# A change to a kernel

A Trainium2 kernel in Tile for eight cores. Each change is traced through the code before it is run; then its result is given, and at the end why.

## The inputs

From the reference program:

~~~python
kernel_name = 'mk_flamingo_gated_d1_seqx_r8_f94d82'
~~~

The reference program's inputs, by name, type and shape, before any split over the cores:

~~~text
x: bfloat16 [64, 128, 128]
ctx_1024: bfloat16 [64, 77, 128]
g_xattn: bfloat16 [1]
g_ffn: bfloat16 [1]
L0_xattn_Wk: bfloat16 [128, 128]
L0_xattn_Wq: bfloat16 [128, 128]
L0_xattn_Wv: bfloat16 [128, 128]
L0_ffn_sim_matrix: bfloat16 [128, 16]
L0_ffn_gates: bfloat16 [16]
L0_ffn_q_proj: bfloat16 [16, 128, 128]
L0_ffn_k_proj: bfloat16 [16, 128, 128]
L0_ffn_v_proj: bfloat16 [16, 128, 128]
L0_ffn_o_proj: bfloat16 [16, 128, 128]
~~~

## The kernel

This version passes the check below. Lines that stand in the diff are not repeated here, as marked.

~~~python
import concourse.bass as bass
from concourse import mybir
from contextlib import ExitStack
from concourse.masks import make_identity
from concourse.libnrt import PhysicalAddress, logical_to_physical_core_id
from concourse.replica_groups import get_dma_mask_from_physical
BF = mybir.dt.bfloat16
F32 = mybir.dt.float32
ALU = mybir.AluOpType
ACTF = mybir.ActivationFunctionType
# ... lines 11 to 26 stand in the diff
def kernel(tc, ins, outs):
# ... lines 28 to 33 stand in the diff
        keep = es.enter_context(tc.sbuf_pool(name="keep", bufs=1))
        dr = es.enter_context(tc.tile_pool(name="dram", bufs=1, space=bass.MemoryType.DRAM))
        psm = es.enter_context(tc.psum_pool(name="psm", bufs=5))
# ... lines 37 to 204 stand in the diff
            n = len(bs)
            b0 = bs[0]
            R = range(n)
            psS = small([128, n, CTX], F32, f"psS{p}")
            for i in R:
# ... lines 210 to 322 stand in the diff
            n = len(GROUPS[p])
# ... lines 324 to 341 stand in the diff
            d = state[p]
            n = len(GROUPS[p])
            R = range(n)
            qk = d["qk"]
            psS = small([128, n, 128], F32, f"psS2{p}")
            for i in R:
# ... lines 348 to 393 stand in the diff
            bs = GROUPS[p]
            for arm in tc.SwitchCoreId([ET.Pool, ET.SP], n=128):
                rank = arm.logical % 8
                home = arm.logical - rank
                if rank == 0:
                    if not entry:
                        cc.wait_entry_barrier(synchronizes=[r[:] for r in recv])
                    tot = 0
                    for r in range(1, 8):
# ... lines 403 to 410 stand in the diff
                    dst = PhysicalAddress.from_phys(logical_to_physical_core_id(home, arm.node_id_4), node_id=arm.node_id_4)
                    m = get_dma_mask_from_physical(arm.pa.phys, dst.phys)
                    cc.remote_dma(recv[p][:, rank, :], ob[:].rearrange("t i c -> t (i c)"), remote_sem=cc.sems[p],
                                  pid=dst.pnc, routing_id=dst.rid, dma_engine_mask=m)
            entry.append(p)
        def run(main, *rest):
            for _ in main:
                for g_ in rest:
                    next(g_, None)
        def chain(*gs):
            for g_ in gs:
                for _ in g_:
                    yield
        def drain(*gs):
# ... lines 425 to 437 stand in the diff
        run(chain(qkv(3), oproj(1)), attn(2), F[4], F[4])
        drain(F[4])
        send(0)
        send(1)
        run(chain(qkv(4), oproj(2)), attn(3))
        send(2)
        A4 = attn(4)
        run(oproj(3), A4, A4)
        drain(A4)
        send(3)
        drain(oproj(4))
        send(4)
~~~

## The check

Each version is built for the chip and then run in the instruction-level simulator with its race detector on. The run must end, and the outputs must be finite and agree with the reference within bounds. A version can fail by a data race, a semaphore race, a deadlock, NaN or inf, wrong values, a read of memory that it has not written, or a refusal by the build. The simulator fills memory that was never written with NaN and refuses most reads of bytes that still belong to an earlier tile. Tile gives a tile its slot at its first write; tiles of one tag take their slots in the order in which the code first writes them, while other ready work may be reordered; a deadlock over slots is found when the kernel is built.

## Change 1, to the kernel above

~~~diff
--- before.py
+++ after.py
@@ -11,16 +11,16 @@
 AX = mybir.AxisListType
 ET = mybir.EngineType
 NB = 8
-T = 128
 C = 128
 E = 16
+EP = 8
 CTX = 77
 EPS = 1e-5
 LN2 = 0.6931471805599453
 RS = 1.0 / (128.0 ** 0.5)
 GROUPS = [[0], [1, 2], [3, 4], [5, 6], [7]]
 NG = len(GROUPS)
-WAITS = 8
+VIA_PE = (0, 1)
 def input_shard_spec():
     ax = ("core_a", "core_b", "hbm")
     return {"x": (ax, None, None), "ctx_1024": (ax, None, None)}
@@ -28,6 +28,7 @@
     nc = tc.nc
     out = outs[0]
     x, ctx = ins["x"], ins["ctx_1024"]
+    V_, A_, P_ = nc.vector, nc.scalar, nc.gpsimd
     with ExitStack() as es:
         cp = es.enter_context(tc.sbuf_pool(name="const", bufs=1))
         sb = es.enter_context(tc.sbuf_pool(name="work", bufs=3))
@@ -37,168 +38,99 @@
         pbg = es.enter_context(tc.psum_pool(name="pbg", bufs=1))
         def small(shape, dt, name):
             return psm.tile(shape, dt, name=name, tag="sm")
-        nc.scalar.preload_act_table_set("natural_log_exp_and_others")
-        ident = cp.tile([128, 128], BF, name="ident")
-        make_identity(nc, ident[:])
-        onesf = cp.tile([128, 128], F32, name="onesf")
-        nc.vector.memset(onesf[:], 1.0)
-        lb = cp.tile([128, 1], F32, name="lb")
-        nc.vector.memset(lb[:], 20.0 * LN2)
-        lb12 = cp.tile([128, 1], F32, name="lb12")
-        nc.vector.memset(lb12[:], 12.0 * LN2)
-        xs0 = cp.tile([128, 1, C], BF, name="xs0")
-        xs1 = cp.tile([128, NB - 1, C], BF, name="xs1")
-        cx = cp.tile([CTX, NB, C], BF, name="cx")
-        wq = cp.tile([128, 128], BF, name="wq")
-        wk = cp.tile([128, 128], BF, name="wk")
-        wv = cp.tile([128, 128], BF, name="wv")
-        sim = cp.tile([128, E], BF, name="sim")
-        gts = cp.tile([128, E], BF, name="gts")
-        gx = cp.tile([128, 1], BF, name="gx")
-        gf = cp.tile([128, 1], BF, name="gf")
-        wts = {n: [cp.tile([128, E // 2, 128], BF, name=f"W{n}{i}") for i in range(2)] for n in "qkvo"}
+        def const(shape, dt, name):
+            return cp.tile(shape, dt, name=name)
+        recv = [keep.tile([128, 8, len(gr) * C], BF, name=f"recv{p}") for p, gr in enumerate(GROUPS)]
+        cc = es.enter_context(tc.collective(replica_groups=[list(range(8))], shared_outs=[r[:] for r in recv], sems=NG))
+        xs0 = const([128, 1, C], BF, "xs0")
+        xs1 = const([128, NB - 1, C], BF, "xs1")
+        cx0 = const([CTX, 1, C], BF, "cx0")
+        cx1 = const([CTX, NB - 1, C], BF, "cx1")
+        wq = const([128, 128], BF, "wq")
+        wk = const([128, 128], BF, "wk")
+        wv = const([128, 128], BF, "wv")
+        sim = const([64, 2, E], BF, "sim")
+        gts = const([128, E], BF, "gts")
+        gx = const([128, 1], BF, "gx")
+        gf = const([128, 1], BF, "gf")
+        wts = {n: [const([128, EP // 2, 2, 128], BF, f"W{n}{i}") for i in range(2)] for n in "qkvo"}
         def xs(b):
             return xs0[:, 0, :] if b == 0 else xs1[:, b - 1, :]
-        xr = x.rearrange("b t c -> t b c")
-        nc.sync.dma_start(out=xs0[:], in_=xr[:, 0:1, :])
-        nc.scalar.dma_start(out=wk[:], in_=ins["L0_xattn_Wk"][:, :])
-        nc.sync.dma_start(out=cx[:], in_=ctx.rearrange("b p c -> p b c"))
-        nc.scalar.dma_start(out=wq[:], in_=ins["L0_xattn_Wq"][:, :])
-        nc.sync.dma_start(out=wv[:], in_=ins["L0_xattn_Wv"][:, :])
-        nc.gpsimd.dma_start(out=gx[:], in_=ins["g_xattn"][:].partition_broadcast(128))
-        nc.gpsimd.dma_start(out=sim[:], in_=ins["L0_ffn_sim_matrix"][:, :])
-        nc.gpsimd.dma_start(out=gts[:], in_=ins["L0_ffn_gates"][:].partition_broadcast(128))
-        nc.gpsimd.dma_start(out=gf[:], in_=ins["g_ffn"][:].partition_broadcast(128))
-        nc.sync.dma_start(out=xs1[:], in_=xr[:, 1:NB, :])
-        for i in range(2):
-            for n_ in "qkv":
-                nc.sync.dma_start(out=wts[n_][i][:], in_=ins[f"L0_ffn_{n_}_proj"][i * 8:i * 8 + 8, :, :].rearrange("e c h -> c e h"))
-        for i in range(2):
-            nc.sync.dma_start(out=wts["o"][i][:], in_=ins["L0_ffn_o_proj"][i * 8:i * 8 + 8, :, :].rearrange("e c h -> c e h"))
-        def wt(n_, e):
-            return wts[n_][e // 8][:, e % 8, :]
-        Sel = cp.tile([128, 4, 128], BF, name="Sel")
-        nc.gpsimd.memset(Sel[:], 0.0)
-        for g_ in range(4):
-            s_ = Sel[32 * g_:32 * g_ + 32]
-            nc.gpsimd.affine_select(out=s_, in_=s_, compare_op=ALU.not_equal, fill=1.0, base=-4 * g_,
-                                    pattern=[[-1, 4], [0, 128]], channel_multiplier=1)
-        recv = [keep.tile([128, 8, len(gr) * C], BF, name=f"recv{p}") for p, gr in enumerate(GROUPS)]
-        cc = es.enter_context(tc.collective(replica_groups=[list(range(8))], shared_outs=[r[:] for r in recv], sems=NG))
-        mv1 = cp.tile([128, NB, 2], F32, name="mv1")
-        rs1 = cp.tile([128, NB], F32, name="rs1")
+        def cx(b):
+            return cx0[:, 0, :] if b == 0 else cx1[:, b - 1, :]
+        def wt(n_, ep, j):
+            return wts[n_][ep // 4][:, ep % 4, j, :]
+        ident = const([128, 128], BF, "ident")
+        ones = const([64, 64], F32, "ones")
+        lb = const([128, 1], F32, "lb")
+        lb12 = const([128, 1], F32, "lb12")
+        Sel = const([128, 2, 2, 64], BF, "Sel")
+        mv1 = const([128, NB, 2], F32, "mv1")
+        rs1 = const([128, NB], F32, "rs1")
         xc = [keep.tile([128, C], F32, name=f"xc{b}") for b in range(NB)]
-        def stats1(lo, hi, eng):
+        rq = const([128, 6], F32, "rq")
+        rqm = const([128, 2], F32, "rqm")
+        wqc = const([128, 128], BF, "wqc")
+        AT = const([128, 128], BF, "AT")
+        vm6 = const([128, 6], F32, "vm6")
+        vm = const([128, 2], F32, "vm")
+        wvE = const([128, C + 1], BF, "wvE")
+        sn = const([64, 2, E], BF, "sn")
+        sg = const([128, E], F32, "sg")
+        sq = const([64, 2, E], F32, "sq")
+        rn = const([64, E], F32, "rn")
+        tgx = const([128, 1], F32, "tgx")
+        tgf = const([128, 1], F32, "tgf")
+        xT, cT, G, V = {}, {}, {}, {}
+        def stats1(lo, hi):
             for b in range(lo, hi):
                 st = sb.tile([128, 6], F32, name=f"st1_{b}", tag="st1")
-                nc.vector.bn_stats(out=st[:], in_=xs(b))
-                nc.vector.bn_aggr(out=mv1[:, b, :], in_=st[:])
-                nc.gpsimd.tensor_scalar(out=xc[b][:], in0=xs(b), scalar1=mv1[:, b, 0:1], scalar2=None, op0=ALU.subtract)
+                V_.bn_stats(out=st[:], in_=xs(b))
+                V_.bn_aggr(out=mv1[:, b, :], in_=st[:])
+                P_.tensor_scalar(out=xc[b][:], in0=xs(b), scalar1=mv1[:, b, 0:1], scalar2=None, op0=ALU.subtract)
+        def scale1(lo, hi):
             r = rs1[:, lo:hi]
-            nc.vector.tensor_scalar(out=r, in0=mv1[:, lo:hi, 1], scalar1=EPS, scalar2=128.0, op0=ALU.add, op1=ALU.mult)
-            nc.scalar.activation(out=r, in_=r, func=ACTF.Ln)
-            nc.scalar.activation(out=r, in_=r, func=ACTF.Exp, scale=-0.5)
-        xT = {}
-        def transpose_x(bs, name):
+            V_.tensor_scalar(out=r, in0=mv1[:, lo:hi, 1], scalar1=EPS, scalar2=128.0, op0=ALU.add, op1=ALU.mult)
+            A_.activation(out=r, in_=r, func=ACTF.Ln)
+            A_.activation(out=r, in_=r, func=ACTF.Exp, scale=-0.5)
+        def tr_x(bs, name):
             ps = small([128, len(bs), 128], BF, "psX" + name)
             for i, b in enumerate(bs):
                 nc.tensor.transpose(out=ps[:, i, :], in_=xs(b), identity=ident[:])
-            t_ = cp.tile([128, len(bs), 128], BF, name="xT" + name)
-            nc.scalar.copy(out=t_[:], in_=ps[:])
+            t_ = const([128, len(bs), 128], BF, "xT" + name)
+            A_.copy(out=t_[:], in_=ps[:])
             for i, b in enumerate(bs):
                 xT[b] = t_[:, i, :]
-        cT, G, V = {}, {}, {}
-        def transpose_ctx(bs, name):
+        def tr_ctx(bs, name):
             ps = small([128, len(bs), CTX + 1], BF, "psC" + name)
             for i, b in enumerate(bs):
-                nc.tensor.transpose(out=ps[:, i, 0:CTX], in_=cx[:, b, :], identity=ident[0:CTX, 0:CTX])
-            t_ = cp.tile([128, len(bs), CTX], BF, name="cT" + name)
-            nc.scalar.copy(out=t_[:], in_=ps[:, :, 0:CTX])
+                nc.tensor.transpose(out=ps[:, i, 0:CTX], in_=cx(b), identity=ident[0:CTX, 0:CTX])
+            t_ = const([128, len(bs), CTX], BF, "cT" + name)
+            A_.copy(out=t_[:], in_=ps[:, :, 0:CTX])
             for i, b in enumerate(bs):
                 cT[b] = t_[:, i, :]
             return t_
-        def keys(t_, bs, name):
-            g = cp.tile([128, len(bs), CTX], BF, name="G" + name)
-            for lo in range(0, len(bs), 4):
-                n = min(4, len(bs) - lo)
-                ps = small([128, n, CTX], F32, f"psG{name}{lo}")
-                nc.tensor.matmul(ps[:], lhsT=AT[:], rhs=t_[:, lo:lo + n, :], start=True, stop=True)
-                nc.scalar.copy(out=g[:, lo:lo + n, :], in_=ps[:])
-            for i, b in enumerate(bs):
-                G[b] = g[:, i, :]
+        def keys(t_, bs, lo, hi, name):
+            n = hi - lo
+            g = const([128, n, CTX], BF, "G" + name)
+            ps = small([128, n, CTX], F32, f"psG{name}")
+            nc.tensor.matmul(ps[:], lhsT=AT[:], rhs=t_[:, lo:hi, :], start=True, stop=True)
+            A_.copy(out=g[:], in_=ps[:])
+            for i in range(n):
+                G[bs[lo + i]] = g[:, i, :]
         def values(bs, name):
             ps = small([CTX, len(bs), C + 1], F32, "psV" + name)
             for i, b in enumerate(bs):
                 nc.tensor.matmul(ps[:, i, :], lhsT=cT[b], rhs=wvE[:], start=True, stop=True)
-            v = cp.tile([CTX, len(bs), C + 1], BF, name="V" + name)
-            nc.scalar.mul(out=v[:], in_=ps[:], mul=tgx[0:CTX, 0:1])
+            v = const([CTX, len(bs), C + 1], BF, "V" + name)
+            A_.mul(out=v[:], in_=ps[:], mul=tgx[0:CTX, 0:1])
             for i, b in enumerate(bs):
                 V[b] = v[:, i, :]
-        stats1(0, 1, None)
-        transpose_x([0], "0")
-        rq = cp.tile([128, 6], F32, name="rq")
-        rqm = cp.tile([128, 2], F32, name="rqm")
-        nc.vector.bn_stats(out=rq[:], in_=wq[:])
-        nc.vector.bn_aggr(out=rqm[:], in_=rq[:])
-        wqc = cp.tile([128, 128], BF, name="wqc")
-        nc.vector.tensor_scalar(out=wqc[:], in0=wq[:], scalar1=rqm[:, 0:1], scalar2=None, op0=ALU.subtract)
-        psA = small([128, 128], F32, "psA")
-        nc.tensor.matmul(psA[:], lhsT=wk[:], rhs=wqc[:], start=True, stop=True)
-        AT = cp.tile([128, 128], BF, name="AT")
-        nc.vector.tensor_copy(out=AT[:], in_=psA[:])
-        t0 = transpose_ctx([0], "0")
-        keys(t0, [0], "0")
-        def tanh(src, name):
-            t_ = cp.tile([128, 1], F32, name=name)
-            nc.scalar.activation(out=t_[:], in_=src[:], func=ACTF.Exp, scale=2.0)
-            nc.vector.tensor_scalar(out=t_[:], in0=t_[:], scalar1=1.0, scalar2=None, op0=ALU.add)
-            nc.vector.reciprocal(out=t_[:], in_=t_[:])
-            nc.vector.tensor_scalar(out=t_[:], in0=t_[:], scalar1=-2.0, scalar2=1.0, op0=ALU.mult, op1=ALU.add)
-            return t_
-        tgx = tanh(gx, "tgx")
-        psW = small([128, 128], BF, "psW")
-        nc.tensor.transpose(out=psW[:], in_=wv[:], identity=ident[:])
-        vm6 = cp.tile([128, 6], F32, name="vm6")
-        vm = cp.tile([128, 2], F32, name="vm")
-        nc.vector.bn_stats(out=vm6[:], in_=psW[:])
-        nc.vector.bn_aggr(out=vm[:], in_=vm6[:])
-        wvE = cp.tile([128, C + 1], BF, name="wvE")
-        nc.vector.tensor_scalar(out=wvE[:, 0:C], in0=psW[:], scalar1=vm[:, 0:1], scalar2=None, op0=ALU.subtract)
-        nc.vector.tensor_copy(out=wvE[:, C:C + 1], in_=vm[:, 0:1])
-        values([0], "0")
+        def tanh_tail(t_):
+            V_.tensor_scalar(out=t_[:], in0=t_[:], scalar1=1.0, scalar2=None, op0=ALU.add)
+            V_.reciprocal(out=t_[:], in_=t_[:])
+            V_.tensor_scalar(out=t_[:], in0=t_[:], scalar1=-2.0, scalar2=1.0, op0=ALU.mult, op1=ALU.add)
         state = [dict() for _ in range(NG)]
-        def setup_rest():
-            transpose_x(list(range(1, 5)), "1")
-            t1 = transpose_ctx(list(range(1, NB)), "1")
-            stats1(1, NB, None)
-            yield
-            keys(t1, list(range(1, NB)), "1")
-            yield
-            values([1, 2], "1")
-            transpose_x(list(range(5, NB)), "2")
-            yield
-            values([3, 4], "2")
-            yield
-            values([5, 6], "3")
-            values([7], "4")
-            yield
-        sn = cp.tile([128, E], BF, name="sn")
-        sg = cp.tile([128, E], F32, name="sg")
-        tgf = []
-        def setup_router():
-            sq = cp.tile([128, E], F32, name="sq")
-            nc.vector.tensor_tensor(out=sq[:], in0=sim[:], in1=sim[:], op=ALU.mult)
-            psN = small([128, E], F32, "psN")
-            nc.tensor.matmul(psN[:], lhsT=onesf[:], rhs=sq[:], start=True, stop=True)
-            rn = cp.tile([128, E], F32, name="rn")
-            nc.vector.tensor_scalar(out=rn[:], in0=psN[:], scalar1=1e-24, scalar2=None, op0=ALU.max)
-            nc.scalar.activation(out=rn[:], in_=rn[:], func=ACTF.Ln, scale=2.0 ** 24)
-            nc.scalar.activation(out=rn[:], in_=rn[:], func=ACTF.Exp, scale=-0.5, bias=lb12[:, 0:1])
-            nc.vector.scalar_tensor_tensor(out=sn[:], in0=sim[:], scalar=RS, in1=rn[:], op0=ALU.mult, op1=ALU.mult)
-            nc.scalar.activation(out=sg[:], in_=gts[:], func=ACTF.Exp, scale=-1.0)
-            nc.vector.tensor_scalar(out=sg[:], in0=sg[:], scalar1=1.0, scalar2=None, op0=ALU.add)
-            nc.vector.reciprocal(out=sg[:], in_=sg[:])
-            tgf.append(tanh(gf, "tgf"))
         def front(p):
             d = state[p]
             bs = GROUPS[p]
@@ -210,113 +142,127 @@
                 nc.tensor.matmul(psS[:, i, :], lhsT=xT[bs[i]], rhs=G[bs[i]], start=True, stop=True)
             yield
             nb = sb.tile([128, n], F32, name=f"nb{p}", tag="nb")
-            nc.vector.tensor_reduce(out=nb[:], in_=psS[:], axis=AX.X, op=ALU.max, negate=True)
-            nc.vector.tensor_tensor(out=nb[:], in0=nb[:], in1=rs1[:, b0:b0 + n], op=ALU.mult)
+            V_.tensor_reduce(out=nb[:], in_=psS[:], axis=AX.X, op=ALU.max, negate=True)
+            V_.tensor_tensor(out=nb[:], in0=nb[:], in1=rs1[:, b0:b0 + n], op=ALU.mult)
             yield
             P = sb.tile([128, n, CTX], BF, name=f"P{p}", tag="P")
             al = sb.tile([128, n], F32, name=f"al{p}", tag="al")
             for i in R:
-                nc.scalar.activation(out=P[:, i, :], in_=psS[:, i, :], func=ACTF.Exp, scale=rs1[:, b0 + i:b0 + i + 1], bias=nb[:, i:i + 1], accum_out=al[:, i:i + 1])
+                A_.activation(out=P[:, i, :], in_=psS[:, i, :], func=ACTF.Exp, scale=rs1[:, b0 + i:b0 + i + 1], bias=nb[:, i:i + 1], accum_out=al[:, i:i + 1])
             yield
             psP = small([CTX, n, 128], BF, f"psP{p}")
             for i in R:
                 nc.tensor.transpose(out=psP[:, i, :], in_=P[:, i, :], identity=ident[:])
-            nc.vector.reciprocal(out=al[:], in_=al[:])
+            V_.reciprocal(out=al[:], in_=al[:])
             yield
             PT = sb.tile([CTX, n, 128], BF, name=f"PT{p}", tag="PT")
-            nc.scalar.copy(out=PT[:], in_=psP[:])
+            A_.copy(out=PT[:], in_=psP[:])
             yield
             psAt = small([128, n, C + 1], F32, f"psAt{p}")
             for i in R:
                 nc.tensor.matmul(psAt[:, i, :], lhsT=PT[:, i, :], rhs=V[bs[i]], start=True, stop=True)
             yield
             x1c = keep.tile([128, n, C], BF, name=f"x1c{p}")
-            m1 = sb.tile([128, n], F32, name=f"m1_{p}", tag="m1_")
-            for i in R:
-                nc.vector.scalar_tensor_tensor(out=x1c[:, i, :], in0=psAt[:, i, 0:C], scalar=al[:, i:i + 1], in1=xc[bs[i]][:], op0=ALU.mult, op1=ALU.add)
-            yield
-            nc.vector.tensor_tensor(out=m1[:], in0=psAt[:, :, C], in1=al[:], op=ALU.mult)
-            nc.vector.tensor_tensor(out=m1[:], in0=m1[:], in1=mv1[:, b0:b0 + n, 0], op=ALU.add)
-            psH = small([128, n, 128], BF, f"psH{p}")
-            for i in R:
-                nc.tensor.transpose(out=psH[:, i, :], in_=x1c[:, i, :], identity=ident[:])
+            for i in R:
+                V_.scalar_tensor_tensor(out=x1c[:, i, :], in0=psAt[:, i, 0:C], scalar=al[:, i:i + 1], in1=xc[bs[i]][:], op0=ALU.mult, op1=ALU.add)
+            yield
+            psH = small([128, 2, n, 128], BF, f"psH{p}")
+            for i in R:
+                for j in range(2):
+                    nc.tensor.transpose(out=psH[:, j, i, :], in_=x1c[:, i, :].rearrange("t (r j) -> t j r", j=2)[:, j:j + 1, :].to_broadcast([128, 2, 64]), identity=ident[:])
             ssq = sb.tile([128, n], F32, name=f"ssq{p}", tag="ssq")
             junk = sb.tile([128, n, C], BF, name=f"junk{p}", tag="junk")
             for i in R:
-                nc.scalar.activation(out=junk[:, i, :], in_=x1c[:, i, :], func=ACTF.Square, accum_out=ssq[:, i:i + 1])
-            yield
-            hT = sb.tile([128, n, 128], BF, name=f"hT{p}", tag="hT")
-            nc.vector.tensor_copy(out=hT[:], in_=psH[:])
-            yield
-            r2 = sb.tile([128, 2, n], F32, name=f"r2{p}", tag=f"r2{p}")
-            nc.vector.tensor_scalar(out=r2[:, 0, :], in0=ssq[:], scalar1=1.0 / C, scalar2=EPS, op0=ALU.mult, op1=ALU.add)
-            nc.vector.tensor_scalar(out=r2[:, 1, :], in0=ssq[:], scalar1=1.0 / C, scalar2=1e-24 / 128.0 * EPS, op0=ALU.mult, op1=ALU.max)
+                A_.activation(out=junk[:, i, :], in_=x1c[:, i, :], func=ACTF.Square, accum_out=ssq[:, i:i + 1])
+            yield
+            hT = sb.tile([128, 2, n, 128], BF, name=f"hT{p}", tag="hT")
+            V_.tensor_copy(out=hT[:], in_=psH[:])
+            yield
+            r2 = keep.tile([128, 2, n], F32, name=f"r2{p}")
+            V_.tensor_scalar(out=r2[:, 1, :], in0=ssq[:], scalar1=1.0 / C, scalar2=1e-24 / 128.0 * EPS, op0=ALU.mult, op1=ALU.max)
+            V_.tensor_scalar(out=r2[:, 0, :], in0=ssq[:], scalar1=1.0 / C, scalar2=EPS, op0=ALU.mult, op1=ALU.add)
             psL = small([128, n, E], F32, f"psL{p}")
             for i in R:
-                nc.tensor.matmul(psL[:, i, :], lhsT=hT[:, i, :], rhs=sn[:], start=True, stop=True)
-            nc.scalar.activation(out=r2[:], in_=r2[:], func=ACTF.Ln, scale=2.0 ** 40)
-            nc.scalar.activation(out=r2[:], in_=r2[:], func=ACTF.Exp, scale=-0.5, bias=lb[:, 0:1])
+                for j in range(2):
+                    nc.tensor.matmul(psL[:, i, :], lhsT=hT[0:64, j, i, :], rhs=sn[:, j, :], start=j == 0, stop=j == 1)
+            A_.activation(out=r2[:], in_=r2[:], func=ACTF.Ln, scale=2.0 ** 40)
+            A_.activation(out=r2[:], in_=r2[:], func=ACTF.Exp, scale=-0.5, bias=lb[:, 0:1])
             yield
             L = sb.tile([128, n, E], F32, name=f"L{p}", tag="L")
             m8 = sb.tile([128, n, 8], F32, name=f"m8{p}", tag="m8")
             for i in R:
-                nc.vector.scalar_tensor_tensor(out=L[:, i, :], in0=psL[:, i, :], scalar=r2[:, 1, i:i + 1], in1=sg[:], op0=ALU.mult, op1=ALU.subtract)
-            for i in R:
-                nc.vector.max(out=m8[:, i, :], in_=L[:, i, :])
+                V_.scalar_tensor_tensor(out=L[:, i, :], in0=psL[:, i, :], scalar=r2[:, 1, i:i + 1], in1=sg[:], op0=ALU.mult, op1=ALU.subtract)
+            for i in R:
+                V_.max(out=m8[:, i, :], in_=L[:, i, :])
             yield
             mp = sb.tile([128, n], F32, name=f"mp{p}", tag="mp")
-            nc.vector.tensor_scalar(out=mp[:], in0=m8[:, :, 0], scalar1=0.0, scalar2=None, op0=ALU.max)
+            V_.tensor_scalar(out=mp[:], in0=m8[:, :, 0], scalar1=0.0, scalar2=None, op0=ALU.max)
+            ex = sb.tile([128, n, E], F32, name=f"ex{p}", tag="ex")
+            for i in R:
+                V_.tensor_scalar(out=ex[:, i, :], in0=L[:, i, :], scalar1=0.0, scalar2=mp[:, i:i + 1], op0=ALU.max, op1=ALU.subtract)
+            A_.activation(out=ex[:], in_=ex[:], func=ACTF.Exp)
+            c4 = sb.tile([128, n], F32, name=f"c4{p}", tag="c4")
+            V_.tensor_scalar(out=c4[:], in0=m8[:, :, 0], scalar1=0.0, scalar2=4.0, op0=ALU.is_gt, op1=ALU.mult)
             thr = sb.tile([128, n], F32, name=f"th{p}", tag="th")
-            nc.vector.scalar_tensor_tensor(out=thr[:], in0=m8[:, :, 0], scalar=0.0, in1=m8[:, :, 1], op0=ALU.is_gt, op1=ALU.add)
-            ex = sb.tile([128, n, E], F32, name=f"ex{p}", tag="ex")
-            nc.vector.scalar_tensor_tensor(out=ex[:], in0=L[:], scalar=0.0, in1=mp[:].unsqueeze(2).to_broadcast([128, n, E]), op0=ALU.max, op1=ALU.subtract)
-            nc.scalar.activation(out=ex[:], in_=ex[:], func=ACTF.Exp)
-            mk = sb.tile([128, n, E], F32, name=f"mk{p}", tag="mk")
-            nc.vector.tensor_tensor(out=mk[:], in0=L[:], in1=thr[:].unsqueeze(2).to_broadcast([128, n, E]), op=ALU.is_ge)
-            nc.vector.scalar_tensor_tensor(out=mk[:], in0=L[:], scalar=0.0, in1=mk[:], op0=ALU.is_gt, op1=ALU.max)
-            yield
-            nc.vector.tensor_tensor(out=ex[:], in0=ex[:], in1=mk[:], op=ALU.mult)
+            for i in R:
+                V_.tensor_scalar(out=thr[:, i:i + 1], in0=c4[:, i:i + 1], scalar1=m8[:, i, 1:2], scalar2=1e-37, op0=ALU.add, op1=ALU.min)
+            yield
             sw = sb.tile([128, n], F32, name=f"sw{p}", tag="sw")
-            nc.vector.tensor_reduce(out=sw[:], in_=ex[:], axis=AX.X, op=ALU.add)
-            nc.vector.reciprocal(out=sw[:], in_=sw[:])
-            nc.vector.tensor_tensor(out=sw[:], in0=sw[:], in1=r2[:, 0, :], op=ALU.mult)
-            yield
-            W = keep.tile([128, n, E, 128], BF, name=f"W{p}")
-            k = 8 if p == 0 else n
-            wr = sb.tile([128, k, E], BF, name=f"wr{p}", tag=f"wr{min(p, 1)}")
-            nc.vector.tensor_tensor(out=wr[:], in0=ex[:].to_broadcast([128, k, E]), in1=sw[:].unsqueeze(2).to_broadcast([128, k, E]), op=ALU.mult)
-            psT = small([k * E, 128], BF, f"psT{p}")
-            nc.tensor.transpose(out=psT[:], in_=wr[:], identity=ident[:])
-            yield
-            wT = sb.tile([k * E, 128], BF, name=f"wT{p}", tag=f"wT{min(p, 1)}")
-            nc.vector.tensor_copy(out=wT[:], in_=psT[:])
-            yield
-            Z = sb.tile([128, n, E, 128], BF, name=f"Z{p}", tag="Z")
-            x1r = keep.tile([128, n, C], F32, name=f"x1r{p}")
-            d.update(W=W, r2=r2, Z=Z, x1r=x1r)
-            if p == 0:
-                pw = [small([128, 4, 128], F32, f"psB{g_}") for g_ in range(4)]
-                for i in range(4):
+            for i in R:
+                V_.scalar_tensor_tensor(out=ex[:, i, :], in0=L[:, i, :], scalar=thr[:, i:i + 1], in1=ex[:, i, :], op0=ALU.is_ge, op1=ALU.mult, accum_out=sw[:, i:i + 1])
+            V_.reciprocal(out=sw[:], in_=sw[:])
+            yield
+            wr = sb.tile([128, 2, EP, n], BF, name=f"wr{p}", tag="wr")
+            for i in R:
+                V_.tensor_scalar(out=wr[:, :, :, i], in0=ex[:, i, :].rearrange("t (ep s) -> t s ep", s=2), scalar1=sw[:, i:i + 1], scalar2=r2[:, 0, i:i + 1], op0=ALU.mult, op1=ALU.mult)
+            W = keep.tile([128, EP, n, 128], BF, name=f"W{p}")
+            Z = sb.tile([128, EP, 2, n, 128], BF, name=f"Z{p}", tag="Z")
+            d.update(W=W, r2=r2, Z=Z)
+            def zmul(e0, e1):
+                k = e1 - e0
+                V_.tensor_tensor(out=Z[:, e0:e1].rearrange("q e j b t -> q e j (b t)"),
+                                     in0=W[:, e0:e1].rearrange("q e b t -> q e (b t)").unsqueeze(2).to_broadcast([128, k, 2, n * 128]),
+                                     in1=hT[:].rearrange("q j b t -> q j (b t)").unsqueeze(1).to_broadcast([128, k, 2, n * 128]), op=ALU.mult)
+            if p in VIA_PE:
+                psT = small([128, n, 128], BF, f"psT{p}")
+                for i in R:
+                    nc.tensor.transpose(out=psT[:, i, :], in_=wr[:, :, :, i].rearrange("t s ep -> t (s ep)").unsqueeze(1).to_broadcast([128, 8, 16]), identity=ident[:])
+                yield
+                wT = sb.tile([128, n, 128], BF, name=f"wT{p}", tag="wTp")
+                V_.tensor_copy(out=wT[:], in_=psT[:])
+                yield
+                pw = [small([128, 2, n, 128], F32, f"psB{p}_{g_}") for g_ in range(4)]
+                for i in range(2):
                     for g_ in range(4):
                         r_ = slice(32 * g_, 32 * g_ + 32)
-                        nc.tensor.matmul(pw[g_][:, i, :], lhsT=Sel[r_, i, :], rhs=wT[r_, :], start=True, stop=True, tile_position=(32 * g_, 0))
+                        nc.tensor.matmul(pw[g_][:, i], lhsT=Sel[r_, i], rhs=wT[r_], start=True, stop=True, tile_position=(32 * g_, 0))
                 yield
                 for g_ in range(4):
-                    nc.scalar.copy(out=W[:, 0, 4 * g_:4 * g_ + 4, :], in_=pw[g_][:])
-                    nc.vector.tensor_tensor(out=Z[:, 0, 4 * g_:4 * g_ + 4, :], in0=W[:, 0, 4 * g_:4 * g_ + 4, :], in1=hT[:, 0, :].unsqueeze(1).to_broadcast([128, 4, 128]), op=ALU.mult)
+                    A_.copy(out=W[:, 2 * g_:2 * g_ + 2], in_=pw[g_][:])
+                    zmul(2 * g_, 2 * g_ + 2)
+                    yield
             else:
+                psT = small([n * E, 128], BF, f"psT{p}")
+                nc.tensor.transpose(out=psT[:], in_=wr[:].rearrange("t s ep b -> t (s ep b)"), identity=ident[:])
+                yield
+                wT = sb.tile([n * E, 128], BF, name=f"wT{p}", tag="wTd")
+                V_.tensor_copy(out=wT[:], in_=psT[:])
                 wd = dr.tile([n * E, 128], BF, name=f"wd{p}")
                 nc.sync.dma_start(out=wd[:], in_=wT[:])
-                nc.sync.dma_start(out=W[:], in_=wd[:].rearrange("(b e) t -> b e t", b=n).partition_broadcast(128))
-                for _ in range(WAITS):
-                    yield
-                for q in range(2):
-                    for i in R:
-                        es_ = slice(q * 8, q * 8 + 8)
-                        nc.vector.tensor_tensor(out=Z[:, i, es_, :], in0=W[:, i, es_, :], in1=hT[:, i, :].unsqueeze(1).to_broadcast([128, 8, 128]), op=ALU.mult)
-                        yield
-            for i in R:
-                nc.gpsimd.tensor_scalar(out=x1r[:, i, :], in0=x1c[:, i, :], scalar1=m1[:, i:i + 1], scalar2=None, op0=ALU.add)
+                for s in range(2):
+                    nc.sync.dma_start(out=W[64 * s:64 * s + 64].rearrange("q e b t -> q (e b t)"),
+                                      in_=wd[8 * n * s:8 * n * (s + 1), :].rearrange("r t -> (r t)").partition_broadcast(64))
+                for _ in range(6):
+                    yield
+                for q in range(0, EP, 2):
+                    zmul(q, q + 2)
+                    yield
+            x1r = keep.tile([128, n, C], F32, name=f"x1r{p}")
+            m1 = sb.tile([128, n], F32, name=f"m1_{p}", tag="m1_")
+            for i in R:
+                V_.scalar_tensor_tensor(out=m1[:, i:i + 1], in0=psAt[:, i, C:C + 1], scalar=al[:, i:i + 1], in1=mv1[:, b0 + i, 0:1], op0=ALU.mult, op1=ALU.add)
+                P_.tensor_scalar(out=x1r[:, i, :], in0=x1c[:, i, :], scalar1=m1[:, i:i + 1], scalar2=None, op0=ALU.add)
+            d.update(x1r=x1r)
             yield
         def qkv(p):
             d = state[p]
@@ -324,18 +270,19 @@
             Z = d["Z"]
             psQK = pbg.tile([128, 2, n, 128], F32, name=f"psQK{p}", tag="qk")
             psV = pbg.tile([128, n, 128], F32, name=f"psVV{p}", tag="v")
-            for e in range(E):
-                f, l = e == 0, e == E - 1
-                nc.tensor.matmul(psQK[:, 0], lhsT=wt("q", e), rhs=Z[:, :, e, :], start=f, stop=l, skip_group_check=True)
-                nc.tensor.matmul(psQK[:, 1], lhsT=wt("k", e), rhs=Z[:, :, e, :], start=False, stop=l, skip_group_check=True)
-                for i in range(n):
-                    nc.tensor.matmul(psV[:, i, :], lhsT=Z[:, i, e, :], rhs=wt("v", e), start=f and i == 0, stop=l, skip_group_check=True)
-                if e % 2 == 1 and not l:
+            for ep in range(EP):
+                for j in range(2):
+                    f, l = ep + j == 0, ep == EP - 1 and j == 1
+                    nc.tensor.matmul(psQK[:, 0], lhsT=wt("q", ep, j), rhs=Z[:, ep, j], start=f, stop=l, skip_group_check=True)
+                    nc.tensor.matmul(psQK[:, 1], lhsT=wt("k", ep, j), rhs=Z[:, ep, j], start=False, stop=l, skip_group_check=True)
+                    for i in range(n):
+                        nc.tensor.matmul(psV[:, i, :], lhsT=Z[:, ep, j, i, :], rhs=wt("v", ep, j), start=f and i == 0, stop=l, skip_group_check=True)
+                if ep < EP - 1:
                     yield
             qk = sb.tile([128, 2, n, 128], BF, name=f"qk{p}", tag="qk")
             v = sb.tile([128, n, 128], BF, name=f"v{p}", tag="vv")
-            nc.scalar.copy(out=qk[:], in_=psQK[:])
-            nc.scalar.copy(out=v[:], in_=psV[:])
+            A_.copy(out=qk[:], in_=psQK[:])
+            V_.tensor_copy(out=v[:], in_=psV[:])
             d.update(qk=qk, v=v)
             yield
         def attn(p):
@@ -348,46 +295,54 @@
                 nc.tensor.matmul(psS[:, i, :], lhsT=qk[:, 0, i, :], rhs=qk[:, 1, i, :], start=True, stop=True)
             yield
             mx = sb.tile([128, n], F32, name=f"mx2{p}", tag="mx2")
-            nc.vector.tensor_reduce(out=mx[:], in_=psS[:], axis=AX.X, op=ALU.max, negate=True)
-            nc.vector.tensor_scalar(out=mx[:], in0=mx[:], scalar1=RS, scalar2=None, op0=ALU.mult)
+            V_.tensor_reduce(out=mx[:], in_=psS[:], axis=AX.X, op=ALU.max, negate=True)
+            V_.tensor_scalar(out=mx[:], in0=mx[:], scalar1=RS, scalar2=None, op0=ALU.mult)
             P = sb.tile([128, n, 128], BF, name=f"P2{p}", tag="P2")
             al2 = sb.tile([128, n], F32, name=f"al2{p}", tag="al2")
             for i in R:
-                nc.scalar.activation(out=P[:, i, :], in_=psS[:, i, :], func=ACTF.Exp, scale=RS, bias=mx[:, i:i + 1], accum_out=al2[:, i:i + 1])
+                A_.activation(out=P[:, i, :], in_=psS[:, i, :], func=ACTF.Exp, scale=RS, bias=mx[:, i:i + 1], accum_out=al2[:, i:i + 1])
             yield
             psP = small([128, n, 128], BF, f"psP2{p}")
             for i in R:
                 nc.tensor.transpose(out=psP[:, i, :], in_=P[:, i, :], identity=ident[:])
             PT = sb.tile([128, n, 128], BF, name=f"PT2{p}", tag="PT2")
-            nc.scalar.copy(out=PT[:], in_=psP[:])
-            yield
-            psO = small([128, n, 128], F32, f"psO{p}")
-            for i in R:
-                nc.tensor.matmul(psO[:, i, :], lhsT=d["v"][:, i, :], rhs=PT[:, i, :], start=True, stop=True)
-            oT = sb.tile([128, n, 128], BF, name=f"oT{p}", tag="oT")
-            nc.scalar.copy(out=oT[:], in_=psO[:])
-            nc.vector.tensor_tensor(out=al2[:], in0=al2[:], in1=d["r2"][:, 0, :], op=ALU.mult)
-            nc.vector.reciprocal(out=al2[:], in_=al2[:])
-            nc.vector.tensor_scalar(out=al2[:], in0=al2[:], scalar1=tgf[0][:, 0:1], scalar2=None, op0=ALU.mult)
-            yield
-            Z2 = sb.tile([128, n, E, 128], BF, name=f"Z2{p}", tag="Z2")
-            for i in R:
-                for q in range(2):
-                    es_ = slice(q * 8, q * 8 + 8)
-                    nc.vector.tensor_tensor(out=Z2[:, i, es_, :], in0=d["W"][:, i, es_, :], in1=oT[:, i, :].unsqueeze(1).to_broadcast([128, 8, 128]), op=ALU.mult)
-                yield
+            A_.copy(out=PT[:], in_=psP[:])
+            yield
+            psO = small([128, 2, n, 128], F32, f"psO{p}")
+            for i in R:
+                for j in range(2):
+                    nc.tensor.matmul(psO[:, j, i, :], lhsT=d["v"][:, i, :].rearrange("t (r j) -> t j r", j=2)[:, j:j + 1, :].to_broadcast([128, 2, 64]), rhs=PT[:, i, :], start=True, stop=True)
+            oT = sb.tile([128, 2, n, 128], BF, name=f"oT{p}", tag="oT")
+            A_.copy(out=oT[:], in_=psO[:])
+            V_.tensor_tensor(out=al2[:], in0=al2[:], in1=d["r2"][:, 0, :], op=ALU.mult)
+            V_.reciprocal(out=al2[:], in_=al2[:])
+            V_.tensor_scalar(out=al2[:], in0=al2[:], scalar1=tgf[:, 0:1], scalar2=None, op0=ALU.mult)
+            yield
+            Z2 = sb.tile([128, EP, 2, n, 128], BF, name=f"Z2{p}", tag="Z2")
             d.update(Z2=Z2, al2=al2)
+            W = d["W"]
+            for e0 in range(0, EP, 2):
+                V_.tensor_tensor(out=Z2[:, e0:e0 + 2].rearrange("q e j b t -> q e j (b t)"),
+                                 in0=W[:, e0:e0 + 2].rearrange("q e b t -> q e (b t)").unsqueeze(2).to_broadcast([128, 2, 2, n * 128]),
+                                 in1=oT[:].rearrange("q j b t -> q j (b t)").unsqueeze(1).to_broadcast([128, 2, 2, n * 128]), op=ALU.mult)
+                if e0 == EP // 2 - 2:
+                    yield
+            yield
         def oproj(p):
             d = state[p]
             n = len(GROUPS[p])
             ob = keep.tile([128, n, C], BF, name=f"ob{p}")
             ps = pbg.tile([128, n, 128], F32, name=f"psOo{p}", tag="o")
+            for ep in range(EP):
+                for j in range(2):
+                    for i in range(n):
+                        nc.tensor.matmul(ps[:, i, :], lhsT=d["Z2"][:, ep, j, i, :], rhs=wt("o", ep, j), start=ep + j + i == 0, stop=ep == EP - 1 and j == 1, skip_group_check=True)
+                if ep % 4 == 3:
+                    yield
             for i in range(n):
-                for e in range(E):
-                    nc.tensor.matmul(ps[:, i, :], lhsT=d["Z2"][:, i, e, :], rhs=wt("o", e), start=e == 0, stop=e == E - 1, skip_group_check=True)
-                nc.vector.scalar_tensor_tensor(out=ob[:, i, :], in0=ps[:, i, :], scalar=d["al2"][:, i:i + 1], in1=d["x1r"][:, i, :], op0=ALU.mult, op1=ALU.add)
-                yield
+                V_.scalar_tensor_tensor(out=ob[:, i, :], in0=ps[:, i, :], scalar=d["al2"][:, i:i + 1], in1=d["x1r"][:, i, :], op0=ALU.mult, op1=ALU.add)
             d.update(ob=ob)
+            yield
         entry = []
         def send(p):
             ob = state[p]["ob"]
@@ -403,8 +358,8 @@
                         m = get_dma_mask_from_physical(
                             logical_to_physical_core_id(home + r, arm.node_id_4), arm.pa.phys)
                         tot += bin(m).count("1")
+                    nc.sync.dma_start(out=out[bs[0]:bs[0] + len(bs), :, :].rearrange("b t c -> t b c"), in_=ob[:])
                     cc.wait_inc(cc.sems[p], tot, acquire=[recv[p][:]])
-                    nc.sync.dma_start(out=out[bs[0]:bs[0] + len(bs), :, :].rearrange("b t c -> t b c"), in_=ob[:])
                     for i, b in enumerate(bs):
                         nc.sync.dma_start(out=out.rearrange("(r b) t c -> b t r c", r=8)[b, :, 1:8, :], in_=recv[p][:, 1:8, i * C:(i + 1) * C])
                 else:
@@ -425,13 +380,139 @@
             for g_ in gs:
                 for _ in g_:
                     pass
-        setup_router()
         F = [front(p) for p in range(NG)]
-        run(F[0], chain(SR := setup_rest(), F[1]))
-        drain(SR)
-        run(qkv(0), F[1], F[1], F[2])
-        drain(F[1])
-        run(qkv(1), attn(0), F[2], F[2], F[3])
+        f0 = lambda: next(F[0], None)
+        f1 = lambda: next(F[1], None)
+        B1 = list(range(1, NB))
+        with tc.manual_schedule(engines={ET.PE, ET.DVE, ET.Activation, ET.Pool, ET.SP}):
+            xr = x.rearrange("b t c -> t b c")
+            cr = ctx.rearrange("b p c -> p b c")
+            nc.sync.dma_start(out=wq[:], in_=ins["L0_xattn_Wq"][:, :])
+            A_.dma_start(out=wk[:], in_=ins["L0_xattn_Wk"][:, :])
+            A_.preload_act_table_set("natural_log_exp_and_others")
+            make_identity(nc, ident[:])
+            P_.dma_start(out=gx[:], in_=ins["g_xattn"][:].partition_broadcast(128))
+            P_.dma_start(out=sim[:], in_=ins["L0_ffn_sim_matrix"].rearrange("(r j) e -> r j e", j=2))
+            P_.dma_start(out=gts[:], in_=ins["L0_ffn_gates"][:].partition_broadcast(128))
+            P_.dma_start(out=gf[:], in_=ins["g_ffn"][:].partition_broadcast(128))
+            nc.sync.dma_start(out=cx0[:], in_=cr[:, 0:1, :])
+            nc.sync.dma_start(out=xs0[:], in_=xr[:, 0:1, :])
+            nc.sync.dma_start(out=wv[:], in_=ins["L0_xattn_Wv"][:, :])
+            nc.sync.dma_start(out=cx1[:], in_=cr[:, 1:NB, :])
+            nc.sync.dma_start(out=xs1[:], in_=xr[:, 1:NB, :])
+            for grp in ((0, "qkv"), (1, "qkv"), (0, "o"), (1, "o")):
+                for n_ in grp[1]:
+                    src = ins[f"L0_ffn_{n_}_proj"].rearrange("e c h -> (e c h)").rearrange("(ep q f) -> q ep f", ep=EP, f=256)
+                    nc.sync.dma_start(out=wts[n_][grp[0]][:].rearrange("q e j h -> q e (j h)"), in_=src[:, grp[0] * 4:grp[0] * 4 + 4, :])
+            V_.memset(ones[:], 1.0)
+            V_.memset(lb[:], 20.0 * LN2)
+            V_.memset(lb12[:], 12.0 * LN2)
+            V_.bn_stats(out=rq[:], in_=wq[:])
+            V_.bn_aggr(out=rqm[:], in_=rq[:])
+            V_.tensor_scalar(out=wqc[:], in0=wq[:], scalar1=rqm[:, 0:1], scalar2=None, op0=ALU.subtract)
+            psA = small([128, 128], F32, "psA")
+            nc.tensor.matmul(psA[:], lhsT=wk[:], rhs=wqc[:], start=True, stop=True)
+            t0 = tr_ctx([0], "0")
+            tr_x([0], "0")
+            V_.tensor_copy(out=AT[:], in_=psA[:])
+            stats1(0, 1)
+            scale1(0, 1)
+            keys(t0, [0], 0, 1, "0")
+            f0()
+            A_.activation(out=tgx[:], in_=gx[:], func=ACTF.Exp, scale=2.0)
+            psW = small([128, 128], BF, "psW")
+            nc.tensor.transpose(out=psW[:], in_=wv[:], identity=ident[:])
+            V_.bn_stats(out=vm6[:], in_=psW[:])
+            V_.bn_aggr(out=vm[:], in_=vm6[:])
+            f0()
+            f0()
+            V_.tensor_scalar(out=wvE[:, 0:C], in0=psW[:], scalar1=vm[:, 0:1], scalar2=None, op0=ALU.subtract)
+            V_.tensor_copy(out=wvE[:, C:C + 1], in_=vm[:, 0:1])
+            tanh_tail(tgx)
+            t1 = tr_ctx(B1, "1")
+            values([0], "0")
+            f0()
+            V_.tensor_tensor(out=sq[:], in0=sim[:], in1=sim[:], op=ALU.mult)
+            stats1(1, 3)
+            f0()
+            f0()
+            tr_x([1, 2], "1")
+            keys(t1, B1, 0, 2, "1")
+            f0()
+            scale1(1, 3)
+            psN = small([64, E], F32, "psN")
+            for j in range(2):
+                nc.tensor.matmul(psN[:], lhsT=ones[:], rhs=sq[:, j, :], start=j == 0, stop=j == 1)
+            V_.tensor_scalar(out=rn[:], in0=psN[:], scalar1=1e-24, scalar2=None, op0=ALU.max)
+            A_.activation(out=rn[:], in_=rn[:], func=ACTF.Ln, scale=2.0 ** 24)
+            A_.activation(out=rn[:], in_=rn[:], func=ACTF.Exp, scale=-0.5, bias=lb12[0:64, 0:1])
+            f0()
+            f0()
+            V_.scalar_tensor_tensor(out=sn[:], in0=sim[:], scalar=RS, in1=rn[:].unsqueeze(1).to_broadcast([64, 2, E]), op0=ALU.mult, op1=ALU.mult)
+            A_.activation(out=sg[:], in_=gts[:], func=ACTF.Exp, scale=-1.0)
+            V_.tensor_scalar(out=sg[:], in0=sg[:], scalar1=1.0, scalar2=None, op0=ALU.add)
+            V_.reciprocal(out=sg[:], in_=sg[:])
+            f0()
+            f1()
+            values([1, 2], "1")
+            P_.memset(Sel[:], 0.0)
+            for g_ in range(4):
+                s_ = Sel[32 * g_:32 * g_ + 32]
+                P_.affine_select(out=s_, in_=s_, compare_op=ALU.not_equal, fill=1.0, base=-2 * g_,
+                                 pattern=[[-1, 2], [-8, 2], [0, 64]], channel_multiplier=1)
+            f0()
+            f1()
+            f0()
+            f1()
+            f0()
+            f0()
+            f1()
+            f0()
+            f1()
+            f0()
+            f1()
+            f0()
+            f1()
+            f0()
+            f0()
+            f0()
+            q0 = qkv(0)
+            next(q0)
+            f1()
+            f1()
+            next(q0)
+            f1()
+            f1()
+            next(q0)
+            f1()
+            f1()
+            next(q0)
+            f1()
+            f1()
+            f1()
+            next(q0)
+            f1()
+            f1()
+            next(q0)
+            f1()
+            f1()
+            f0()
+            next(q0)
+            drain(q0)
+            drain(F[1])
+            drain(F[0])
+            stats1(3, NB)
+            scale1(3, NB)
+            A_.activation(out=tgf[:], in_=gf[:], func=ACTF.Exp, scale=2.0)
+            tanh_tail(tgf)
+        tr_x([3, 4, 5, 6], "2")
+        keys(t1, B1, 2, 4, "2")
+        values([3, 4], "2")
+        keys(t1, B1, 4, 7, "3")
+        tr_x([7], "3")
+        values([5, 6], "3")
+        values([7], "4")
+        run(qkv(1), attn(0), F[2], F[2], F[2], F[3])
         drain(F[2])
         run(chain(qkv(2), oproj(0)), attn(1), F[3], F[3], F[4])
         drain(F[3])
~~~

### Trace

1. The diff in order.
   - Constants: `T` and `WAITS` go; `EP = 8` and `VIA_PE = (0, 1)` arrive.
   - Setup: tiles are named first, and `recv` and `cc` move up. `cx` is split into `cx0` and `cx1`; `sim` becomes [64, 2, E]; weights become [128, 4, 2, 128]; `Sel` becomes [128, 2, 2, 64].
   - Helpers: `stats1` is split, `scale1` is added, and `keys` takes a range.
   - `front`: paired experts, new threshold code, and a PE path for groups 0 and 1 with four `psB` tiles of tag "sm". The read of `psAt` for `m1` moves to the end.
   - `qkv`, `attn`, `oproj`: expert-pair indexing with `j`.
   - `send`: the own-rows store goes before `cc.wait_inc`.
   - Driver: `tc.manual_schedule` over five engines, with calls of `f0`, `f1` and `next(q0)`.

2. Expert layout. Two experts hold 2·128·128 = 32768 elements, which is 128 rows of f = 256. Row q is therefore s·64 + c//2, and f is (j, h). `hT` for a given j takes columns `[:, j:j + 1, :].to_broadcast([128, 2, 64])`, so rows q and q + 64 hold the same channel 2r + j. `W` differs between the halves by s. Each product Z·w contracts over s and r, and the j loop covers both parities. This agrees with the sum over 16 experts.

3. Does `Sel` pick the right row? `wr[:, :, :, i]` flattened is s·8 + ep, repeated eight times, so `psT` row r holds index r mod 16. In block g, `affine_select` fills where p − 2g − i − 8s = 0. For g = 3, i = 1, s = 1, p = 15, meaning ep 7, s 1. `W[:, 2*g_:2*g_+2]` receives ep 6 and 7. The last trip matches, as does the first (p = 0). `Sel` is written before f0's sixteenth call, its first reader.

4. Does the new threshold select the same experts? With m0 > 0, thr = min(m1 + 4, 1e-37). L lies above about −2, so thr is 1e-37 and exactly the positive logits pass. With m0 ≤ 0, c4 = 0 and thr = m1, the top two. This agrees with the removed mask.

5. Moved reads of setup data. `wvE` is written before `values([0], "0")`; `tanh_tail(tgx)` also precedes it. `sn` and `sg` are written before f0's tenth and eleventh calls. `xT` and `G` for blocks 1 and 2 come before f1's first call, and `V` for them before its sixth. `tgf` is written before `attn`. Each is closed by code order.

6. `send`: the store of `ob` does not touch `recv`; only the later stores do, and they stay after `cc.wait_inc(..., acquire=[recv[p][:]])`. Closed.

7. PSUM slots. `psm` has `bufs=5`, and `small` gives everything the one tag "sm". `psB1_g` is [128, 2, 2, 128] F32, 2048 bytes, one bank. `pbg` holds tags qk, v and o, another three banks, so 5 + 3 = 8 fills the PSUM of eight banks that the Trainium skill gives per partition. No sixth "sm" slot exists.

8. The pieces of `front` for groups 0 and 1, counted by `yield`: 1 psS, 2 nb, 3 P, 4 psP, 5 PT, 6 psAt, 7 x1c, 8 psH, 9 hT, 10 psL, 11 L, 12 ex and thr, 13 sw, 14 psT, 15 wT, 16 four psB with their matmuls, 17 to 20 one `A_.copy` plus `zmul` each, 21 `m1` and `x1r`. Piece 21 reads `psAt[:, i, C:C + 1]`, so `psAt` holds its slot from piece 6 to piece 21.

9. The driver, run by hand. f0 is called ten times up to psL0. Then come f1(1), f0(11), f1(2), f0(12), f1(3), f0(13), f0(14), f1(4), f0(15), f1(5), f0(16), f1(6), f0(17), f1(7), f0(18), f0(19), f0(20). Then `next(q0)` alternates with f1(8, 9), f1(10, 11), f1(12, 13), f1(14, 15, 16), f1(17, 18), f1(19, 20). Only after these stands the f0() that runs piece 21 of group 0.

10. First pinch, f0(16): live are psAt0 and psB0_0 to psB0_3, five in all. psT0 was freed by the copy in f0(15), and psP1 by f1(5). f1(6) writes psAt1 and needs psB0_0 freed. Its copy on ACT stands in f0(17) and needs only PE matmuls already issued ahead of psAt1. PE waits briefly; no cycle.

11. Second pinch, f1(16): does it also fit? psT1 is freed by the copy in f1(15), and psH1 and psL1 are freed too. Still held are psAt0 (its last reader is f0's piece 21) and psAt1 (its last reader is f1's piece 21, in `drain(F[1])`). Four psB1 tiles are wanted: 2 + 4 = 6 against 5. The loop is `for i in range(2)` outside `for g_ in range(4)`, so psB1_0, _1, _2 take the last three slots at i = 0, and psB1_3 needs one more before any i = 1 matmul is issued.

12. Who can free a slot? psB1_0 is freed by `A_.copy(out=W[:, 0:2], in_=pw[0][:])` of f1(17), which needs its i = 1 matmul, behind psB1_3's i = 0 matmul on PE. psAt0 is freed by DVE's `m1` in f0's piece 21. Ahead of it on DVE stand the `zmul` calls of f1(17) to f1(20). They read W1, which those ACT copies write. PE waits for DVE, DVE for ACT, ACT for PE.

13. Could DVE take `m1` of group 0 early, since its operands are ready? The block names PE, DVE and Activation in `tc.manual_schedule(engines=...)`, under which their code order is the schedule. The Trainium skill states ACT and VectorE queues to be strict FIFO, and matmuls in program order. Freeing psAt1 is no way out, since its reader comes later still.

14. Weighing. Layouts, threshold, setup writes and the send order close. The six-into-five count in step 11 depends on no timing, only on the fixed order, and it would be met when the kernel is built. The forecast is a deadlock over the "sm" slots at group 1's four `psB` tiles. The doubt left is how strictly the manual schedule keeps DVE in code order.

Verdict before the run: it deadlocks (chance of passing: 12 in 100).

### Result

The version was refused by the build.

~~~text
AssertionError: matmul: the stationary operand (lhsT) lowers to [[128, 128], [0, 2], [2, 64]], which must be a [K, M] pattern with exactly one free dimension (got 3 dims including the partition dim); slice or rearrange lhsT so its free dims merge (the compiler back end: "RHS AP can only have one free dimension")
~~~

## Trying a fix

The message refuses an lhsT of partition step 128, a repeat [0, 2] and a stride [2, 64]: two free dimensions. For group 0, n is 1, so rows of `x1c` and `v` hold 128 elements; both `to_broadcast([128, 2, 64])` operands give that pattern. The `x1c` transpose is traced first, and a transpose takes its data as lhsT. The change added both, and the same slip in `wr` with `to_broadcast([128, 8, 16])`. The patch puts the repeats in memory: DVE copies write them and PE reads one contiguous dimension. The paired layout stays. Steps 11 and 12 also hold: at `psB1_3` six tiles want five slots, because the change moved the `m1` read of `psAt` to the last piece. That read returns beside `x1c`.

~~~diff
--- before.py
+++ after.py
@@ -166,9 +166,14 @@
             for i in R:
                 V_.scalar_tensor_tensor(out=x1c[:, i, :], in0=psAt[:, i, 0:C], scalar=al[:, i:i + 1], in1=xc[bs[i]][:], op0=ALU.mult, op1=ALU.add)
+            xd = sb.tile([128, n, 2, 2, 64], BF, name=f"xd{p}", tag="xd")
+            m1 = sb.tile([128, n], F32, name=f"m1_{p}", tag="m1_")
+            for i in R:
+                V_.tensor_copy(out=xd[:, i], in_=x1c[:, i, :].rearrange("t (r j) -> t j r", j=2).unsqueeze(2).to_broadcast([128, 2, 2, 64]))
+                V_.scalar_tensor_tensor(out=m1[:, i:i + 1], in0=psAt[:, i, C:C + 1], scalar=al[:, i:i + 1], in1=mv1[:, b0 + i, 0:1], op0=ALU.mult, op1=ALU.add)
             yield
             psH = small([128, 2, n, 128], BF, f"psH{p}")
             for i in R:
                 for j in range(2):
-                    nc.tensor.transpose(out=psH[:, j, i, :], in_=x1c[:, i, :].rearrange("t (r j) -> t j r", j=2)[:, j:j + 1, :].to_broadcast([128, 2, 64]), identity=ident[:])
+                    nc.tensor.transpose(out=psH[:, j, i, :], in_=xd[:, i, j].rearrange("t h r -> t (h r)"), identity=ident[:])
             ssq = sb.tile([128, n], F32, name=f"ssq{p}", tag="ssq")
             junk = sb.tile([128, n, C], BF, name=f"junk{p}", tag="junk")
@@ -225,7 +230,10 @@
                                      in1=hT[:].rearrange("q j b t -> q j (b t)").unsqueeze(1).to_broadcast([128, k, 2, n * 128]), op=ALU.mult)
             if p in VIA_PE:
+                wx = sb.tile([128, n, 8, 16], BF, name=f"wx{p}", tag="wx")
+                for i in R:
+                    V_.tensor_copy(out=wx[:, i], in_=wr[:, :, :, i].rearrange("t s ep -> t (s ep)").unsqueeze(1).to_broadcast([128, 8, 16]))
                 psT = small([128, n, 128], BF, f"psT{p}")
                 for i in R:
-                    nc.tensor.transpose(out=psT[:, i, :], in_=wr[:, :, :, i].rearrange("t s ep -> t (s ep)").unsqueeze(1).to_broadcast([128, 8, 16]), identity=ident[:])
+                    nc.tensor.transpose(out=psT[:, i, :], in_=wx[:, i].rearrange("t k e -> t (k e)"), identity=ident[:])
                 yield
                 wT = sb.tile([128, n, 128], BF, name=f"wT{p}", tag="wTp")
@@ -259,7 +267,5 @@
                     yield
             x1r = keep.tile([128, n, C], F32, name=f"x1r{p}")
-            m1 = sb.tile([128, n], F32, name=f"m1_{p}", tag="m1_")
-            for i in R:
-                V_.scalar_tensor_tensor(out=m1[:, i:i + 1], in0=psAt[:, i, C:C + 1], scalar=al[:, i:i + 1], in1=mv1[:, b0 + i, 0:1], op0=ALU.mult, op1=ALU.add)
+            for i in R:
                 P_.tensor_scalar(out=x1r[:, i, :], in0=x1c[:, i, :], scalar1=m1[:, i:i + 1], scalar2=None, op0=ALU.add)
             d.update(x1r=x1r)
@@ -281,7 +287,8 @@
                     yield
             qk = sb.tile([128, 2, n, 128], BF, name=f"qk{p}", tag="qk")
-            v = sb.tile([128, n, 128], BF, name=f"v{p}", tag="vv")
+            v = sb.tile([128, n, 2, 2, 64], BF, name=f"v{p}", tag="vv")
             A_.copy(out=qk[:], in_=psQK[:])
-            V_.tensor_copy(out=v[:], in_=psV[:])
+            for i in range(n):
+                V_.tensor_copy(out=v[:, i], in_=psV[:, i, :].rearrange("t (r j) -> t j r", j=2).unsqueeze(2).to_broadcast([128, 2, 2, 64]))
             d.update(qk=qk, v=v)
             yield
@@ -312,5 +319,5 @@
             for i in R:
                 for j in range(2):
-                    nc.tensor.matmul(psO[:, j, i, :], lhsT=d["v"][:, i, :].rearrange("t (r j) -> t j r", j=2)[:, j:j + 1, :].to_broadcast([128, 2, 64]), rhs=PT[:, i, :], start=True, stop=True)
+                    nc.tensor.matmul(psO[:, j, i, :], lhsT=d["v"][:, i, j].rearrange("t h r -> t (h r)"), rhs=PT[:, i, :], start=True, stop=True)
             oT = sb.tile([128, 2, n, 128], BF, name=f"oT{p}", tag="oT")
             A_.copy(out=oT[:], in_=psO[:])
~~~

Each patched stationary operand is one contiguous run of 128 with the old values in the old order, so the refusal should not recur. With `psAt` freed in piece 7, group 1 needs at most its four `psB` tiles and `psT1`, which fits five slots. The copies take a few KiB per partition of SBUF and precede their readers. The remaining risk is a further fault in the manual order or in another new access pattern, neither of which has been built. Chance of passing: 71 in 100.

The patched version passed the check.

The build now accepts the operands and the check passes; the patched version was not run on a chip. The patch cures the refusal. It keeps the pairing and the manual schedule, but adds vector-engine copies ahead of the transposes and gives up the late `m1` read. No run tested the `m1` hunk alone, so the deadlock over slots stays unproven.

## Why change 1 failed

The deciding rule, exactly one free dimension for `lhsT`, comes from the message. The Trainium skill adds that a transpose computes `in.T @ identity`, which puts `in_` under the same rule as a matmul's stationary operand. Before the change the `psH` transposes read plain `x1c[:, i, :]` and the `psO` matmuls plain `d["v"][:, i, :]`, each a contiguous run.

On a chip. The build refuses this version, so no program exists and nothing reaches a chip.

The trace in hindsight. Step 2 quoted `.to_broadcast([128, 2, 64])` and used it to derive the layout, without asking whether the tensor engine accepts such an operand. Step 3 did the same with the eightfold repeat of `wr`, and the `psO` operand was never visited. Step 14 therefore counted the layouts as closed while this operand form was unchecked, and the verdict forecast a deadlock where the build refused an operand.

Steps 7 to 12 recount correctly: five slots, `psAt0` and `psAt1` held to piece 21, and four `psB1` tiles at `f1`'s sixteenth call. The build stopped before this could show, so the deadlock was never run. Step 13 took `tc.manual_schedule` to fix the order on the vector engine, which nothing printed proves. The patched version lacks this hazard: `m1`, the last reader of `psAt`, is computed in piece 7, well before the four `psB` tiles.

To carry over. When a change feeds a matmul or transpose a sliced, rearranged or broadcast stationary operand, write out its [step, count] pairs and check that the free dimensions merge into one before reasoning about values.
